# A change to a kernel

A Trainium2 kernel in raw Bass. Each change is traced through the code before it is run; then its result is given, and at the end why.

## The inputs

The reference program's inputs, by name, type and shape:

~~~text
L0_attn_x: float32 [2, 512, 256]
L0_attn_Wq: float32 [256, 256]
L0_attn_bq: float32 [256]
L0_attn_Wk: float32 [64, 256]
L0_attn_bk: float32 [64]
L0_attn_Wv: float32 [64, 256]
L0_attn_bv: float32 [64]
L0_attn_Wo: float32 [256, 256]
L0_attn_bo: float32 [256]
L0_ffn_w_gate: float32 [256, 8]
L0_ffn_w1: float32 [8, 256, 1024]
L0_ffn_w2: float32 [8, 1024, 256]
L0_c: float32 [2, 256]
L0_wmod: float32 [256, 1536]
~~~

## The kernel

This version passes the check below. Parts that the changes do not touch are left out, as marked.

~~~python
from contextlib import ExitStack
import concourse.bass as bass
from concourse import mybir
F32 = mybir.dt.float32
F32R = mybir.dt.float32r
BF16 = mybir.dt.bfloat16
I32 = mybir.dt.int32
ALU = mybir.AluOpType
ACT = mybir.ActivationFunctionType
AX_X = mybir.AxisListType.X
P = 128
def adaln_attention_moe_kernel(nc, x, c_t, wmod, wkqv_t, bkq, bv, wo_t, bo, w_gate, w1, w2,
                               rope_cos, rope_sin, rope_rot, out):
    B = c_t.shape[1]
    S, D = x.shape
    T = S // B
    HD = 8
# ... lines 18 to 21 left out
    E, _, F = w1.shape
    CAP = S // E
    DC = D // P
    NT = S // P
    TB = T // P
# ... lines 27 to 30 left out
    FAR = 4 * S
    TAGS = 4
    PARTS = 2
    COMBOS = PARTS * PARTS
    ROWS = COMBOS * HD
    ZERO_ROW = ROWS
    HALVES = 2
    BROWS = P // HALVES
    SHIFT_ROW = BROWS - PARTS
    PAIRS = G // HALVES
# ... lines 41 to 43 left out
    SCALE = float(HD) ** -0.5
    assert (P, T, TB, G, DC, CAP, NG % SLOTS) == (128, 512, 4, 4, 2, P, 0)
# ... lines 46 to 48 left out
    routed_dram = nc.dram_tensor("routed_scratch", (E * CAP, D + TAGS), F32, kind="Internal").ap()
    x1_dram = nc.dram_tensor("x1_scratch", (S, D), F32, kind="Internal").ap()
    with ExitStack() as ctx:
        def sb(name, shape, dt):
            return ctx.enter_context(nc.sbuf_tensor("sb_" + name, shape, dt))
# ... lines 54 to 56 left out
        bank = [max_pair[i // HALVES][:, i % HALVES, :] for i in range(PAIRS * HALVES)]
        bank += [ctx.enter_context(nc.psum_tensor(f"bank{i}", [P, 512], F32)) for i in range(4, 8)]
        o_bank, last_bank = bank[6], bank[7]
        EXP_BANKS, FOURTH_BANK = [4, 5, 7], 3
        B_TILES = -(-(HKV + HQ) * HD // P)
        TILE_ROWS = [min(P, (HKV + HQ) * HD - n * P) for n in range(B_TILES)] * B
        Q_ROW = HKV * HD
        V_ROW = TILE_ROWS[-1]
        assert V_ROW + HKV * HD == P and V_ROW % (P // 2) == 0
        PROJ_BANK = [4, 5, 4, 6, 7, 5]
        ROT_BANK = [7, 5, 5, 6, 7, 5]
        ROWS_BANK = [7, 6]
# ... lines 69 to 75 stand in the diff
        wbuf = sb("experts", [P, 2 * E * CHUNK], F32)
        pbuf = sb("probs", [P, 2 * G * T], F32)
        attn_at = -(-nc.sbuf_base // 32) * 32
        qx_words, kx_words = SLOTS * PAIRS * T, SLOTS * T
        sb("qk_arena", [P, qx_words + kx_words], F32)
        qx = nc.alloc_sbuf_tensor_at("sb_qx", [P, SLOTS, PAIRS, T], F32, offset=attn_at)
        kx = nc.alloc_sbuf_tensor_at("sb_kx", [P, SLOTS, T], F32, offset=attn_at + 4 * qx_words)
        late = nc.alloc_sbuf_tensor_at("sb_late", [P, qx_words + kx_words], F32, offset=attn_at)
        xres = sb("x", [P, NT, D], F32)
        vx = sb("vx", [P, NG * TB * WIDE + HD + 1], F32)
        attn = sb("attn", [P, B * DC, TB, P], F32)
        rows = sb("mod_rows", [P, 4, B, D], F32)
        osb = sb("o_sbuf", [P, T], F32)
        wo_ga = sb("wo_ga", [P, B, DC, D], F32)
        h2_cols = sb("h2_cols", [P, 2, B, DC], F32)
        wg_sb = sb("w_gate", [P, DC, P // TB], F32)
        bkq_sb = sb("bkq", [P, B_TILES], F32)
        ident = sb("ident", [P, P], F32)
        before = sb("before", [P, P], BF16)
        ones_h = sb("ones_h", [P, P], BF16)
        cT = sb("cT", [P, DC, B], F32)
        c_exp = sb("c_exp", [P, DC, B], F32)
        silu = sb("silu", [P, DC, B], F32)
        mod_scale = sb("mod_scale", [P, DC, B], F32)
        mod_shift = sb("mod_shift", [P, DC, B], F32)
        stats = sb("stats", [P, NT, 6], F32)
        meanvar = sb("meanvar", [P, NT, 2], F32)
        rstd = sb("rstd", [P, NT], F32)
        minus_half = sb("minus_half", [P, NT], F32)
        negmax = sb("negmax", [P, 2, HALVES, PAIRS, TB], F32)
        negparts = sb("negparts", [P, HALVES, PARTS, PAIRS, TB], F32)
# ... lines 107 to 116 stand in the diff
        slot_no = sb("slot_no", [P, CAP], F32)
        slot_i = sb("slot_i", [P, NT], I32)
        at = [6 * CHUNK]
        def early(words):
            at[0] += words
            assert at[0] <= 2 * E * CHUNK
# ... lines 123 to 127 left out
        b0_words = [[early(T) for _ in range(2)] for _ in range(3)]
        b0_parts = [early(PARTS * T).rearrange("p (a t) -> p a t", a=PARTS) for _ in range(3)]
        assert at[0] >= 9 * CHUNK
        b1_words = [[early(T) for _ in range(2)] for _ in range(3)]
        b1_parts = [early(PARTS * T).rearrange("p (a t) -> p a t", a=PARTS) for _ in range(3)]
# ... lines 133 to 137 left out
        place = nc.alloc_sbuf_tensor_at("sb_place", [P, PAIRS + 1, PARTS, P], F32, offset=experts_at)
# ... lines 139 to 143 left out
        xn = pbuf[:, 0:S * D // P].rearrange("p (t d) -> p t d", t=NT)
        hT = attn[:].rearrange("p a b c -> p (a b c)").rearrange("p (c s) -> p c s", c=DC)
        HALF = S * D // P
        h2_at = 2 * (E - 1) * CHUNK + HALF // B
        h2x = wbuf[:, h2_at:h2_at + NT * (D + TAGS)].rearrange("p (t d) -> p t d", t=NT)
        h2 = h2x[:, :, 0:D]
        attnT = [wbuf[:, h2_at - 2 * T:h2_at - T], wbuf[:, h2_at - T:h2_at],
                 wbuf[:, h2_at + NT * (D + TAGS):h2_at + NT * (D + TAGS) + T], pbuf[:, 2 * G * T - T:]]
        ga_bo = attnT[2].rearrange("p (b d) -> p b d", b=B)
        rows_at = h2_at + NT * (D + TAGS) + T
# ... lines 154 to 156 left out
        h2T = late[:, 0:HALF].rearrange("p (b c s) -> p b c s", b=B, c=DC)
# ... lines 158 to 164 left out
        picks = pbuf[:, E * (D + TAGS):E * (D + TAGS) + NT * CAP].rearrange("p (t s) -> p t s", t=NT)
# ... lines 166 to 184 left out
        Q_ENDS = [((n + 1) * P - Q_ROW) // HD for n in range(B_TILES - 1)] + [HQ]
# ... lines 186 to 189 left out
        ident_done, masks_done, rows_clear = sem("ident_done"), sem("masks_done"), sem("rows_clear")
# ... lines 191 to 193 left out
        stats_done = sem("stats_done")
        var_done, rstd_done, xn_done = map(sem, ("var_done", "rstd_done", "xn_done"))
        xT_done, hT_by_dve, hT_by_act = map(sem, ("xT_done", "hT_by_dve", "hT_by_act"))
        proj_done, v_turned, biased, rotated = map(
            sem, ("proj_done", "v_turned", "biased", "rotated"))
        rot_read, rot_copied, vx_done = map(sem, ("rot_read", "rot_copied", "vx_done"))
# ... lines 200 to 205 left out
        place_clear, place_done, placed = map(sem, ("place_clear", "place_done", "placed"))
# ... lines 207 to 210 left out
        xg_done = sem("xg_done")
# ... lines 212 to 214 left out
        slot_filled, slot_taken, tile_filled, tile_taken, pv_done = map(
            sem, ("slot_filled", "slot_taken", "tile_filled", "tile_taken", "pv_done"))
        neg_hi, neg_done, first_turned, first_shift = map(
            sem, ("neg_hi", "neg_done", "first_turned", "first_shift"))
        o_saved, rden_done = map(sem, ("o_saved", "rden_done"))
        h2_norm, rT_saved, gate_tagged = map(
            sem, ("h2_norm", "rT_saved", "gate_tagged"))
        w_in = [sem(f"w_in{k}") for k in range(2)]
        aT_done, aT_by_dve, aT_by_act, wo_done = map(
            sem, ("aT_done", "aT_by_dve", "aT_by_act", "wo_done"))
        var2_done, rstd2_done, h2_done, h2T_done, h2T_by_dve, h2T_by_act = map(
            sem, ("var2_done", "rstd2_done", "h2_done", "h2T_done", "h2T_by_dve", "h2T_by_act"))
        gate_pad, logits_T_done, logits_T_saved, h2_turned, h2_back = map(
            sem, ("gate_pad", "logits_T_done", "logits_T_saved", "h2_turned", "h2_back"))
        logits_done, gate_sub, gate_exp, onehot_done, count_done = map(
            sem, ("logits_done", "gate_sub", "gate_exp", "onehot_done", "count_done"))
        slots_done, scattered, rT_done = map(sem, ("slots_done", "scattered", "rT_done"))
        routed_in = [sem(f"routed_in{k}") for k in range(E)]
        w7_in, tags_done = sem("w7_in"), sem("tags_done")
        h_done, gelu_done, y_done, y_saved = map(sem, ("h_done", "gelu_done", "y_done", "y_saved"))
# ... lines 235 to 242 stand in the diff
            sem, ("token_done", "slots_clear", "gain_done", "y_scaled"))
        x1_in = [sem(f"x1_in{k}") for k in range(2)]
        y_out = [sem(f"y_out{k}") for k in range(2)]
        block = ctx.enter_context(nc.Block())
        AHEAD = TB - 1
# ... lines 248 to 273 left out
        for n in range(len(tile_no_of)):
            if n < fourth_from:
                to = EXP_BANKS[n % 3]
            else:
                to = ([FOURTH_BANK] + [EXP_BANKS[(fourth_from + k) % 3] for k in range(3)])[(n - fourth_from) % 4]
            tile_bank.append(bank[to])
            tile_before.append(last_in.get(to))
            last_in[to] = n
# ... lines 282 to 284 left out
        def _(sp):
            sp.dma_start(cT[:], c_t.rearrange("(c p) b -> p c b", p=P)).then_inc(c_in, 16)
            sp.dma_start(xres[:, 0:TB, :], x_v[:, 0:TB, :]).then_inc(x_in[0], 16)
# ... lines 288 to 297 left out
            sp.dma_start(xres[:, TB:, :], x_v[:, TB:, :]).then_inc(x_in[1], 16)
            sp.dma_start(wmod_sb[:, :, 2 * D:], wmod_v[:, :, 2 * D:]).then_inc(wmod_rest_in, 16)
            sp.dma_start(bo_sb[:], bo.rearrange("(a n) -> a n", a=1).to_broadcast([P, D])).then_inc(vo_bias_in, 16)
# ... lines 301 to 366 left out
            sp.dma_start(rows[:].rearrange("p m b d -> p (m b d)"),
                         mod_dram.rearrange("(a m) b d -> a (m b d)", a=1).to_broadcast([P, 4 * B * D])
                         ).then_inc(rows_in, 16)
            sp.dma_start(cols_rows, mod_dram.rearrange("m b (c p) -> (m b c) p", p=P)[B * DC:3 * B * DC, :]
                         ).then_inc(cols_in, 16)
            for g in range(2, NG):
                period(g)
# ... lines 374 to 380 stand in the diff
            for e in range(E):
                sp.dma_start(routed[:, e, :], routed_dram[e * CAP:(e + 1) * CAP, :]).then_inc(routed_in[e], 16)
            sp.wait_ge(first_done, 1)
            sp.dma_start(w1_sb[E - 1], w1_v[E - 1]).then_inc(w7_in, 16)
            sp.dma_start(w2_sb[E - 1], w2_v[E - 1]).then_inc(w7_in, 16)
            sp.wait_ge(x1_out, 16 * B)
        @block.gpsimd
        def _(pool):
            step = [0]
            def link(ins):
                step[0] += 1
                ins.then_inc(pool_step, 1)
                pool.wait_ge(pool_step, step[0])
            link(nc.gpsimd.memset(ident[:], 0.0))
            nc.gpsimd.affine_select(out=ident[:], in_=ident[:], compare_op=ALU.not_equal, fill=1.0,
                                    base=0, pattern=[[-1, P]], channel_multiplier=1).then_inc(ident_done, 1)
            link(nc.gpsimd.memset(minus_half[:], -0.5))
# ... lines 398 to 400 left out
            for a in range(PARTS):
                for i in range(PAIRS + 1):
                    lo = Q_ROW + i * HALVES * HD
                    source = ident[:, lo:lo + HALVES * HD].rearrange("p (h d) -> p h d", h=HALVES) if i < PAIRS else \
                        ident[:, 0:HD].unsqueeze(1).to_broadcast([P, HALVES, HD])
                    to = place[:, i, a, :].rearrange("p (h z) -> p h z", h=HALVES)[:, :, 0:ROWS].rearrange(
                        "p h (d x y) -> p h d x y", x=PARTS, y=PARTS)
                    for z in range(PARTS):
                        nc.gpsimd.tensor_copy((to[:, :, :, z, a] if i < PAIRS else to[:, :, :, a, z]).bitcast(F32R),
                                              source).then_inc(place_done, 1)
            for b in range(B):
                ts = slice(b * TB, (b + 1) * TB)
                pool.wait_ge(var_done, b + 1)
                nc.gpsimd.tensor_tensor(rstd[:, ts], rstd[:, ts], minus_half[:, ts],
                                        ALU.pow).then_inc(rstd_done, 1)
                pool.wait_ge(rstd_done, b + 1)
            link(nc.gpsimd.memset(ones_h[:], 1.0))
            nc.gpsimd.affine_select(out=before[:], in_=ones_h[:], compare_op=ALU.is_gt, fill=0.0,
                                    base=0, pattern=[[1, P]], channel_multiplier=-1).then_inc(masks_done, 1)
            pool.wait_ge(masks_done, 1)
            nc.gpsimd.iota(expert_no[:], pattern=[[0, NT], [-1, E]], base=E, channel_multiplier=0,
                           allow_small_or_imprecise_dtypes=True).then_inc(masks_done, 1)
            pool.wait_ge(masks_done, 2)
            nc.gpsimd.iota(slot_no[:], pattern=[[1, CAP]], base=0, channel_multiplier=0,
                           allow_small_or_imprecise_dtypes=True).then_inc(masks_done, 1)
            pool.wait_ge(masks_done, 3)
            pool.wait_ge(rope_in, 48)
            for n in range(1, 6):
                r = TILE_ROWS[n]
                biased_w, turned_w = (w[0:r, :] for w in tile_words[n])
                hi, lo = (tile_parts[n][0:r, a, :] for a in range(PARTS))
# ... lines 432 to 442 left out
                link(nc.gpsimd.tensor_tensor(lo, lo, hi, ALU.subtract))
# ... lines 444 to 446 left out
                b, lo, hi = n // B_TILES, (0 if n == 3 else Q_ENDS[n % B_TILES - 1]), Q_ENDS[n % B_TILES]
                pool.dma_start(q_rows(b, lo, hi), q_parts(b, lo, hi)).then_inc(qx_by_pool[n], 16)
# ... lines 449 to 454 left out
            for m in (0, 3):
                gate = rows[:, m].rearrange("p b d -> p (b d)")
                link(nc.gpsimd.tensor_scalar(sign, gate, 0.0, 2.0, ALU.is_ge, ALU.mult))
                link(nc.gpsimd.tensor_scalar(sign, sign, -1.0, None, ALU.add))
                link(nc.gpsimd.tensor_tensor(gate, gate, sign, ALU.mult))
                link(nc.gpsimd.tensor_scalar(gate, gate, GATE_MIN, None, ALU.max))
                link(nc.gpsimd.tensor_tensor(gate, gate, sign, ALU.mult))
            pool.wait_ge(wo_in, 32)
            for b in range(B):
                nc.gpsimd.tensor_tensor(wo_ga[:, b], wo_sb[:], rows[:, 0, b].unsqueeze(1).to_broadcast([P, DC, D]),
                                        ALU.mult).then_inc(wo_scaled, 1)
                pool.wait_ge(wo_scaled, b + 1)
            for b in range(B):
                link(nc.gpsimd.tensor_tensor(ga_bo[:, b], rows[:, 0, b], bo_sb[:], ALU.mult))
                for t in range(b * TB, (b + 1) * TB):
                    nc.gpsimd.tensor_tensor(xres[:, t], xres[:, t], ga_bo[:, b], ALU.add).then_inc(xg_done, 1)
                    pool.wait_ge(xg_done, t + 1)
            nc.gpsimd.memset(zeros_row[:], 0.0).then_inc(zeros_done, 1)
            pool.wait_ge(zeros_done, 1)
            link(nc.gpsimd.memset(h2x[:, :, D:], 0.0))
            nc.gpsimd.iota(h2x[:, :, D:D + 1], pattern=[[-P, NT], [0, 1]], base=FAR, channel_multiplier=-1,
                           allow_small_or_imprecise_dtypes=True).then_inc(tags_done, 1)
            pool.wait_ge(tags_done, 1)
            pool.dma_start(routed_dram.rearrange("(p e) d -> p e d", p=P),
                           zeros_row[:].unsqueeze(1).to_broadcast([P, E, D + TAGS])).then_inc(routed_zero, 16)
            for k in range(NT // 2):
                ts = slice(2 * k, 2 * k + 2)
                pool.wait_ge(var2_done, k + 1)
                nc.gpsimd.tensor_tensor(rstd[:, ts], rstd[:, ts], minus_half[:, ts],
# ... lines 484 to 494 stand in the diff
                    pool.indirect_dma_start(
                        routed_dram[:, :], bass.IndirectOffsetOnAxis(ap=slot_i[:, t:t + 1], axis=0),
                        h2x[:, t, :], None, bounds_check=E * CAP - 1, oob_is_err=False).then_inc(scattered, 16)
            pool.wait_ge(h2_done, 1)
            scatter(0)
# ... lines 500 to 526 left out
        def _(act):
            act.wait_ge(c_in, 16)
            nc.scalar.activation(c_exp[:], cT[:], ACT.Exp, scale=-1.0).then_inc(c_exp_done, 1)
            def modulate(b, c):
                act.wait_ge(mod_saved, 2)
                act.wait_ge(xT_done, 2 * b + c + 1)
                nc.scalar.activation(hT[:, c, b * T:(b + 1) * T], bank[X_BANK[2 * b + c]][:], ACT.Identity,
                                     bias=mod_shift[:, c, b:b + 1],
                                     scale=mod_scale[:, c, b:b + 1]).then_inc(hT_by_act, 1)
            def add_bias(n):
# ... lines 537 to 540 left out
                nc.scalar.activation(tile_words[n][0][0:r, :], bank[PROJ_BANK[n]][0:r, :], ACT.Identity,
                                     bias=bkq_sb[0:r, n % B_TILES:n % B_TILES + 1]).then_inc(biased, 1)
            def copy_rotated(n):
                r = TILE_ROWS[n]
                act.wait_ge(rotated, n + 1)
                nc.scalar.copy(tile_words[n][1][0:r, :], bank[ROT_BANK[n]][0:r, :]).then_inc(rot_copied, 1)
            def copy_rows(half):
# ... lines 548 to 550 left out
                if half == 0:
                    nc.scalar.copy(dst, src).then_inc(rows_copied, 1)
                else:
                    nc.scalar.activation(dst[:, 0:D], src[:, 0:D], ACT.Identity,
                                         bias=one[0:B]).then_inc(rows_copied, 1)
                    nc.scalar.copy(dst[:, D:], src[:, D:]).then_inc(rows_copied, 1)
# ... lines 557 to 567 left out
            nc.scalar.copy(turn_sign, bank[SIGN_BANK][:, 0:1]).then_inc(sign_saved, 1)
# ... lines 569 to 571 left out
            nc.scalar.activation(kx[:, 0, :].bitcast(F32R), bank[PLACE_BANK[PAIRS]][:], ACT.Identity,
                                 bias=k_ones).then_inc(first_k_in, 1)
            act.wait_ge(placed, 3)
            nc.scalar.copy(qx[:, 0, 1, :].bitcast(F32R), bank[PLACE_BANK[1]][:]).then_inc(first_k_in, 1)
# ... lines 576 to 584 left out
            nc.scalar.copy(shift_rows[:, 0, :], bank[TURN_BANK][0:PARTS * G * TB, 0:P]).then_inc(first_shift, 1)
# ... lines 586 to 589 left out
            def save_shift(g):
# ... lines 591 to 593 left out
                nc.scalar.copy(shift_rows[:, g % 2, :],
                               tile_bank[tile_no_of["shift", g]][0:PARTS * G * TB, 0:P]).then_inc(tile_taken, 1)
            def save_o(pair):
                act.wait_ge(pv_done, 2 * TB * (pair + 1))
                nc.scalar.copy(osb[:], o_bank[:]).then_inc(o_saved, 1)
            for g in range(NG):
                for j in range(TB):
                    for i in range(G):
# ... lines 602 to 605 left out
                        nc.scalar.activation(probs[:, j % 2, i, :], tile_bank[n][:], ACT.Exp,
                                             scale=SCALE).then_inc(tile_taken, 1)
                        if (j, i) == TURN_AT and g + 1 < NG:
                            save_shift(g + 1)
                        if (j, i) == (0, G - 1) and g > 0 and g % 2 == 0:
                            save_o(g // 2 - 1)
            act.wait_ge(logits_T_done, 1)
            act.wait_ge(cols_done, 1)
            nc.scalar.copy(logits_T, bank[2][:, P:2 * P]).then_inc(logits_T_saved, 1)
# ... lines 615 to 628 stand in the diff
            gate_exps(1)
            act.wait_ge(h2_turned, 1)
# ... lines 631 to 636 stand in the diff
                for k in range(2):
                    act.wait_ge(h_done, 2 * e + k + 1)
                    if e >= 2 and k == 0:
                        act.wait_ge(y_done, e - 1)
                    nc.scalar.activation(
                        gelu[:, e % 2, k * FT // 2:(k + 1) * FT // 2, :].rearrange("p f s -> p (f s)"),
                        bank[2 * (e % 2) + k][:], ACT.Gelu_apprx_tanh).then_inc(gelu_done, 1)
        @block.vector
        def _(dve):
            step = [0]
            def link(ins):
                step[0] += 1
                ins.then_inc(dve_step, 1)
                dve.wait_ge(dve_step, step[0])
            nc.vector.memset(one[:], 1.0).then_inc(consts, 1)
            nc.vector.memset(wg_sb[:].rearrange("p c e -> p (c e)"), 0.0).then_inc(gate_pad, 1)
            nc.vector.memset(place[:].rearrange("p a b c -> p (a b c)"), 0.0).then_inc(place_clear, 1)
            link(nc.vector.memset(k_ones, 0.0))
            for h in range(HALVES):
                link(nc.vector.memset(k_ones[BASE[h] + ZERO_ROW:BASE[h] + BROWS], 1.0))
            nc.vector.memset(kx[:].rearrange("p a b -> p (a b)"), 1.0).then_inc(consts, 1)
            link(nc.vector.memset(vx[:], 0.0))
# ... lines 659 to 661 left out
            link(nc.vector.tensor_scalar_add(c_exp[:], c_exp[:], 1.0))
            link(nc.vector.reciprocal(c_exp[:], c_exp[:]))
            nc.vector.tensor_tensor(silu[:], cT[:], c_exp[:], ALU.mult).then_inc(silu_done, 1)
            def row_stats(tiles):
                for t in tiles:
                    nc.vector.bn_stats(stats[:, t, :], xres[:, t, :]).then_inc(stats_done, 1)
            def norm_stats(b):
                row_stats(range(b * TB, (b + 1) * TB))
                dve.wait_ge(stats_done, TB * (b + 1))
                for t in range(b * TB, (b + 1) * TB):
                    ins = nc.vector.bn_aggr(meanvar[:, t, :], stats[:, t, :])
                link(ins)
                ts = slice(b * TB, (b + 1) * TB)
                nc.vector.tensor_scalar(rstd[:, ts], meanvar[:, ts, 1], EPS, None, ALU.add).then_inc(var_done, 1)
            def normalise(b, tiles=range(TB)):
                dve.wait_ge(rstd_done, b + 1)
                for t in [b * TB + t for t in tiles]:
                    nc.vector.tensor_scalar(xn[:, t, :], xres[:, t, :], meanvar[:, t, 0:1], rstd[:, t:t + 1],
                                            ALU.subtract, ALU.mult).then_inc(xn_done, 1)
# ... lines 681 to 689 left out
            nc.vector.tensor_scalar(hT[:, 0, 0:T], bank[X_BANK[0]][:], mod_scale[:, 0, 0:1], mod_shift[:, 0, 0:1],
                                    ALU.mult, ALU.add).then_inc(hT_by_dve, 1)
            dve.wait_ge(x_in[1], 16)
            norm_stats(1)
            def rope_split():
                biased_w, turned_w = tile_words[0]
                hi, lo = (parts_0[:, a, :] for a in range(PARTS))
# ... lines 697 to 700 left out
                nc.vector.tensor_tensor(turned_w, bank[ROT_BANK[0]][:], sin_sb, ALU.mult).then_inc(rot_read, 1)
                dve.wait_ge(rot_read, 1)
                link(nc.vector.tensor_tensor(turned_w, turned_w, cos_part, ALU.add))
                nc.vector.tensor_copy(hi.bitcast(F32R), turned_w).then_inc(split_by_dve, 1)
                dve.wait_ge(split_by_dve, 1)
                nc.vector.tensor_tensor(lo.bitcast(F32R), turned_w, hi, ALU.subtract).then_inc(split_by_dve, 1)
# ... lines 707 to 712 left out
            def take_max(g, j, i):
                n = slot_no_of["max", g, j, i]
                dve.wait_ge(slot_filled, n + 1)
                nc.vector.tensor_reduce(negmax[:, g % 2, :, i, j], max_pair[n % 2][:], AX_X, ALU.max,
                                        negate=True).then_inc(slot_taken, 1)
            def split_max(g):
# ... lines 719 to 724 left out
                hi, lo = (negparts[:, :, a].rearrange("p h i j -> p h (i j)") for a in range(PARTS))
                nc.vector.tensor_copy(hi.bitcast(F32R), whole).then_inc(neg_hi, 1)
                dve.wait_ge(neg_hi, g + 1)
                nc.vector.tensor_tensor(lo, whole, hi, ALU.subtract).then_inc(neg_done, 1)
            def norm(pair, from_bank):
                n = slot_no_of["out", pair]
                dve.wait_ge(slot_filled, n + 1)
                o = from_bank.rearrange("p (q i c) -> p q i c", q=TB, i=G)
# ... lines 733 to 735 left out
                for e in range(2):
                    u = (2 * pair + e) % SLOTS
                    last = nc.vector.tensor_tensor(
                        attn[:, pair // 2, :, u * G * HD:(u + 1) * G * HD].rearrange("p q (i d) -> p q i d", i=G),
                        o[:, :, :, e * (HD + 1):e * (HD + 1) + HD],
                        rden[:, :, :, e:e + 1].to_broadcast([P, TB, G, HD]), ALU.mult)
# ... lines 742 to 747 left out
            def period(g):
                for j in range(TB):
                    if maxima_of(g, j)[0] < NG:
                        for i in range(PAIRS):
                            take_max(*maxima_of(g, j), i)
                    if j == 0 and g + 1 < NG:
                        split_max(g + 1)
                    if j == 1 and g > 0 and g % 2 == 0:
# ... lines 756 to 772 stand in the diff
                link(nc.vector.tensor_tensor(h2[:, ts], h2[:, ts],
                                             rows[:, 2, b].unsqueeze(1).to_broadcast([P, TB, D]), ALU.mult))
                nc.vector.tensor_tensor(h2[:, ts], h2[:, ts],
                                        rows[:, 1, b].unsqueeze(1).to_broadcast([P, TB, D]),
                                        ALU.add).then_inc(h2_done, 1)
            def over_e(ap):
# ... lines 779 to 832 stand in the diff
                link(ins)
                nc.vector.tensor_scalar(rstd[:, ts], meanvar[:, ts, 1], EPS, None, ALU.add).then_inc(var2_done, 1)
# ... lines 835 to 845 stand in the diff
            nc.vector.tensor_copy(attnT[2], bank[1][:]).then_inc(aT_by_dve, 1)
            normalise_pair(1)
# ... lines 848 to 876 stand in the diff
                dve.wait_ge(routed_in[e], 16)
                nc.vector.tensor_scalar(token_of[:, e:e + 1], routed[:, e, D:D + 1], -1.0, float(FAR),
                                        ALU.mult, ALU.add).then_inc(token_done, 1)
                if e == 0:
                    return
                dve.wait_ge(rT_done, e)
                nc.vector.tensor_copy(routedT[:, :, e * CAP:(e + 1) * CAP],
                                      bank[6 + e % 2][:, 0:DC * CAP].rearrange("p (c s) -> p c s", c=DC)
# ... lines 885 to 888 left out
            for e in range(E):
# ... lines 890 to 892 left out
                nc.vector.tensor_scalar(share, rows[:, 3, 0], g0, None, ALU.mult).then_inc(gain_done, 1)
                dve.wait_ge(gain_done, 2 * e + 1)
                nc.vector.scalar_tensor_tensor(out=gain, in0=rows[:, 3, 1], scalar=g1, in1=share,
                                               op0=ALU.mult, op1=ALU.add).then_inc(gain_done, 1)
# ... lines 897 to 900 left out
                nc.vector.tensor_tensor(y_slots[:, e % 2, :], bank[4 + e % 2][:, 0:D], gain,
                                        ALU.mult).then_inc(y_saved, 1)
                dve.wait_ge(y_saved, e + 1)
                dve.wait_ge(x1_in[e % 2], 16 * (e // 2 + 1))
                nc.vector.tensor_tensor(y_slots[:, e % 2, :], y_slots[:, e % 2, :], x1_slots[:, e % 2, :],
                                        ALU.add).then_inc(y_scaled, 1)
# ... lines 907 to 909 left out
        def _(pe):
            def keep_clock(times, to=3, blocks=4):
                for _ in range(times):
                    nc.tensor.matmul(bank[to][:, 0:blocks * P].rearrange("p (t q) -> p t q", t=blocks), ident[:],
                                     ident[:].unsqueeze(1).to_broadcast([P, blocks, P]), start=True, stop=True)
            pe.wait_ge(ident_done, 1)
            keep_clock(3)
# ... lines 917 to 936 left out
            def project(n, chunks=range(DC)):
                b, r, lo = n // B_TILES, P, n % B_TILES * P
# ... lines 939 to 1041 left out
            def transpose_max(to):
                return nc.tensor.transpose(to[0:PARTS * G * TB, 0:P],
                                           negparts[:].rearrange("p h a i j -> p (h a i j)"), ident[:])
# ... lines 1045 to 1064 left out
            def transpose_o(to):
                for q in range(TB):
                    last = nc.tensor.transpose(to[:, q * P:(q + 1) * P], osb[:, q * P:(q + 1) * P], ident[:])
                return last
            def transpose_attn(k, to):
                for q in range(TB):
                    last = nc.tensor.transpose(bank[to][:, q * P:(q + 1) * P], attn[:, k, q, :], ident[:])
                last.then_inc(aT_done, 1)
            def wo_product(k, to):
                b = 2 * k // TB
                for t in range(2 * k, 2 * k + 2):
                    q = t % TB
                    for c in range(DC):
                        last = nc.tensor.matmul(bank[to][:, (t % 2) * D:(t % 2 + 1) * D],
# ... lines 1079 to 1096 stand in the diff
            def logits(b):
                for c in range(DC):
                    for t in range(TB):
                        last = nc.tensor.matmul(bank[2][32 * t:32 * (t + 1), P:2 * P], wg_sb[:, c, :],
                                                h2T[:, b, c, t * P:(t + 1) * P],
                                                start=(c == 0), stop=(c == DC - 1))
                last.then_inc(logits_T_done, 1)
            def turn_logits(b):
                pe.wait_ge(logits_T_saved, b + 1)
                nc.tensor.transpose(bank[2][:, 0:P], logits_T, ident[:]).then_inc(logits_done, 1)
            def turn_h2_back(b):
                for t in range(TB):
                    for c in range(DC):
                        at = (t % 2 * DC + c) * P
                        last = nc.tensor.transpose(bank[6 + t // 2][:, at:at + P],
                                                   h2T[:, b, c, t * P:(t + 1) * P], ident[:])
                last.then_inc(h2_turned, 1)
            def count(b):
                pe.wait_ge(onehot_done, b + 1)
                nc.tensor.matmul(bank[3][:, 0:TB * E], before[:],
                                 onehot[:, b * TB:(b + 1) * TB, :].rearrange("p t e -> p (t e)"),
                                 start=True, stop=False)
                for t in range(b * TB + TB - 1):
                    first = max(t + 1 - b * TB, 0)
                    last = nc.tensor.matmul(
                        bank[3][:, first * E:TB * E].rearrange("p (t e) -> p t e", e=E), ones_h[:],
                        onehot[:, t:t + 1, :].to_broadcast([P, TB - first, E]), start=False,
                        stop=(t == b * TB + TB - 2))
                last.then_inc(count_done, 1)
            def first_batch(piece):
                if piece == 0:
                    pe.wait_ge(slot_taken, slot_no_of["out", NG // 2 - 2] + 1)
                    pe.wait_ge(cols_in, 16)
                    nc.tensor.transpose(bank[2][:, 0:2 * B * DC], cols_rows,
                                        ident[0:2 * B * DC, 0:2 * B * DC]).then_inc(cols_done, 1)
# ... lines 1132 to 1145 left out
                elif piece == 5:
                    pe.wait_ge(x1_done, 2)
# ... lines 1148 to 1201 left out
            pe.wait_ge(biased, 6)
            pe.wait_ge(vx_done, B)
            pe.wait_ge(rows_copied, 1)
            pe.wait_ge(masks_done, 2)
            for g in range(NG):
                period(g)
# ... lines 1208 to 1249 stand in the diff
                pe.wait_ge(routed_in[e], 16)
                if e >= 3:
                    pe.wait_ge(rT_saved, e - 2)
                for c in range(DC):
                    last = nc.tensor.transpose(bank[6 + e % 2][:, c * P:(c + 1) * P],
                                               routed[:, e, c * P:(c + 1) * P], ident[:])
# ... lines 1256 to 1258 left out
            def hidden(e):
                if e == 0:
                    pe.wait_ge(first_by_dve, 1)
                    pe.wait_ge(first_by_act, 1)
# ... lines 1263 to 1268 left out
                for k in range(2):
                    for f in range(FT // 2):
                        f0 = (k * FT // 2 + f) * P
                        for c in range(DC):
                            last = nc.tensor.matmul(bank[2 * (e % 2) + k][:, f * P:(f + 1) * P],
                                                    w1_sb[e][:, c, f0:f0 + P],
                                                    routedT[:, c, e * CAP:(e + 1) * CAP],
# ... lines 1276 to 1298 left out
def kernel(L0_attn_x, L0_attn_Wq, L0_attn_bq, L0_attn_Wk, L0_attn_bk, L0_attn_Wv, L0_attn_bv, L0_attn_Wo,
# ... lines 1300 to 1307 left out
    B, T, D = a["x"].shape
    HD = 8
# ... lines 1310 to 1334 left out
~~~

## The check

Each version is built for the chip and then run in the instruction-level simulator with its race detector on. The run must end, and the outputs must be finite and agree with the reference within bounds. A version can fail by a data race, a semaphore race, a deadlock, NaN or inf, wrong values, a read of memory that it has not written, or a refusal by the build. The simulator fills memory that was never written with NaN and refuses most reads of bytes that still belong to an earlier tile. The race detector takes semaphore waits and drains, with what follows from them, as order. Queue order serves between TensorE's matmuls and transposes, except in the row-tile case below; on another engine it does not order a compute instruction's write after an earlier compute instruction's read, whatever the distance. It also counts as data races, when nothing orders them, two engines on one PSUM bank and 32-partition quadrant, reads included; two matmuls from different row tiles of one tiling mode into one bank and quadrant; and two Pool instructions in which different Q7 cores both read or both write the same 16 partitions, the cores being counted from each operand's start partition. A wait on an engine's compute instruction covers its earlier compute instructions. Most reads of SBUF or PSUM bytes last written under another tensor's name are refused, padding included.

## Change 1, to the kernel above

~~~diff
--- before.py
+++ after.py
@@ -69,7 +69,8 @@
         PLACE_BANK = [1, 7, 0]
         V_BANK = [4, 4]
         TURN_BANK, SIGN_BANK = 4, 6
-        X1_BANKS = ((4, 5), (1, 6))
+        X1_BANK = {TB: 4, TB + 1: 5, TB + 2: 1, TB + 3: 6}
+        H2_BANKS = ((0, 1), (0, 7))
         X_BANK = [0, 1, 6, 7]
         CHUNK = DC * F
         experts_at = -(-nc.sbuf_base // 32) * 32
@@ -107,10 +108,10 @@
         shift_rows = sb("shift_rows", [PARTS * G * TB, 2, P], F32)
         rden = sb("rden", [P, TB, G, 2], F32)
         expert_no = sb("expert_no", [P, NT, E], F32)
-        g_work = sb("g_work", [P, 2, NT, E], F32)
-        g_one = sb("g_one", [P, 8, NT], F32)
+        g_work = sb("g_work", [P, 3, NT, E], F32)
+        g_one = sb("g_one", [P, 7, NT], F32)
         onehot = sb("onehot", [P, NT, E], BF16)
-        gate_e, is_top = g_work[:, 0], g_work[:, 1]
+        gate_e, is_top, gate_x = g_work[:, 0], g_work[:, 1], g_work[:, 2]
         one = sb("one", [P, 1], F32)
         zeros_row = wbuf[:, 2 * E * CHUNK - (D + TAGS):]
         token_of = sb("token_of", [P, E], I32)
@@ -235,8 +236,9 @@
         x1_done, x1_written, x1_out = map(sem, ("x1_done", "x1_written", "x1_out"))
         wo_scaled, cols_in, cols_done, cols_saved = map(
             sem, ("wo_scaled", "cols_in", "cols_done", "cols_saved"))
-        slot_kept, picks_by_pool, picks_by_dve, first_by_dve, first_by_act = map(
-            sem, ("slot_kept", "picks_by_pool", "picks_by_dve", "first_by_dve", "first_by_act"))
+        picks_by_dve, first_by_dve, first_by_act = map(
+            sem, ("picks_by_dve", "first_by_dve", "first_by_act"))
+        expert_marked, x1_by_act = map(sem, ("expert_marked", "x1_by_act"))
         first_done = sem("first_done")
         exps_taken, place_taken = sem("exps_taken"), sem("place_taken")
         token_done, slots_clear, gain_done, y_scaled = map(
@@ -374,7 +376,9 @@
             x1_v = x1_dram.rearrange("(t p) d -> p t d", p=P)
             for b in range(B):
                 ts = slice(b * TB, (b + 1) * TB)
-                sp.wait_ge(x1_done, TB // 2 * (b + 1))
+                sp.wait_ge(x1_done, 2 + b)
+                if b:
+                    sp.wait_ge(x1_by_act, 1)
                 sp.dma_start(x1_v[:, ts, :], xres[:, ts, :]).then_inc(x1_written, 16)
                 sp.dma_start(out_v[:, ts, :], xres[:, ts, :]).then_inc(x1_out, 16)
             sp.wait_ge(scattered, 16 * NT)
@@ -484,11 +488,6 @@
                                         ALU.pow).then_inc(rstd2_done, 1)
                 pool.wait_ge(rstd2_done, k + 1)
             pool.wait_ge(routed_zero, 16)
-            pool.wait_ge(slot_kept, 1)
-            for t in range(TB):
-                nc.gpsimd.tensor_scalar(picks[:, t], slot_no[:], g_one[:, 7, t:t + 1], None,
-                                        ALU.is_equal).then_inc(picks_by_pool, 1)
-                pool.wait_ge(picks_by_pool, t + 1)
             def scatter(b):
                 pool.wait_ge(slots_done, b + 1)
                 for t in range(b * TB, (b + 1) * TB):
@@ -615,14 +614,18 @@
             save_o(NG // 2 - 1)
             def gate_exps(b):
                 act.wait_ge(gate_sub, b + 1)
-                e_b = gate_e[:, b * TB:(b + 1) * TB]
-                nc.scalar.activation(e_b, e_b, ACT.Exp).then_inc(gate_exp, 1)
+                ts = slice(b * TB, (b + 1) * TB)
+                nc.scalar.activation(gate_x[:, ts], gate_e[:, ts], ACT.Exp).then_inc(gate_exp, 1)
             gate_exps(0)
             act.wait_ge(aT_done, 4)
             nc.scalar.copy(attnT[3], bank[0][:]).then_inc(aT_by_act, 1)
+            act.wait_ge(h2_norm, NT)
+            for t in (TB + 2, TB + 3):
+                last = nc.scalar.copy(xres[:, t, :], bank[X1_BANK[t]][:, 0:D])
+            last.then_inc(x1_by_act, 1)
             act.wait_ge(cols_saved, 1)
             act.wait_ge(h2T_done, DC + 1)
-            nc.scalar.activation(h2T[:, 1, 0, :], bank[0][:], ACT.Identity, bias=h2_cols[:, 0, 1, 0:1],
+            nc.scalar.activation(h2T[:, 1, 0, :], bank[H2_BANKS[1][0]][:], ACT.Identity, bias=h2_cols[:, 0, 1, 0:1],
                                  scale=h2_cols[:, 1, 1, 0:1]).then_inc(h2T_by_act, 1)
             act.wait_ge(logits_T_done, 2)
             nc.scalar.copy(logits_T, bank[2][:, P:2 * P]).then_inc(logits_T_saved, 1)
@@ -631,6 +634,7 @@
             for k in range(2):
                 nc.scalar.copy(h2[:, TB + 2 * k:TB + 2 * k + 2, :],
                                bank[6 + k][:].rearrange("p (t d) -> p t d", t=2)).then_inc(h2_back, 1)
+            nc.scalar.activation(c_exp[:], cT[:], ACT.Gelu_apprx_tanh)
             act.wait_ge(first_done, 1)
             nc.scalar.copy(routedT[:, 1, 0:CAP], bank[5][:, 0:CAP]).then_inc(first_by_act, 1)
             for e in range(E):
@@ -756,17 +760,17 @@
                         norm(g // 2 - 1, max_pair[slot_no_of["out", g // 2 - 1] % 2][:, 0, :])
             for g in range(NG - 1):
                 period(g)
-            def residual(k, from_banks):
+            def residual(k, from_bank):
                 dve.wait_ge(wo_done, k + 1)
                 if k == 0:
                     dve.wait_ge(xg_done, NT)
-                n = 2 // len(from_banks)
-                for i, from_bank in enumerate(from_banks):
-                    ts = slice(2 * k + i, 2 * k + i + n)
-                    y = bank[from_bank][:, 0:n * D].rearrange("p (t d) -> p t d", t=n)
-                    last = nc.vector.tensor_tensor(xres[:, ts, :], xres[:, ts, :], y, ALU.add)
-                last.then_inc(x1_done, 1)
+                ts = slice(2 * k, 2 * k + 2)
+                nc.vector.tensor_tensor(xres[:, ts, :], xres[:, ts, :],
+                                        bank[from_bank][:].rearrange("p (t d) -> p t d", t=2), ALU.add).then_inc(x1_done, 1)
                 dve.wait_ge(x1_done, k + 1)
+            def residual_of_tile(t):
+                dve.wait_ge(wo_done, 2 + t - TB + 1)
+                return nc.vector.tensor_tensor(xres[:, t, :], xres[:, t, :], bank[X1_BANK[t]][:, 0:D], ALU.add)
             def modulate_rows(b):
                 ts = slice(b * TB, (b + 1) * TB)
                 dve.wait_ge(h2T_done, DC * (b + 1))
@@ -779,54 +783,65 @@
                 return ap.unsqueeze(2).to_broadcast([P, TB, E])
             def of_batch(b):
                 ts = slice(b * TB, (b + 1) * TB)
-                return [gate_e[:, ts], is_top[:, ts]] + [g_one[:, k, ts] for k in range(7)]
-            def start_gates(b):
-                gates, tops, top = of_batch(b)[0:3]
+                return [gate_e[:, ts], is_top[:, ts], gate_x[:, ts]] + [g_one[:, k, ts] for k in range(7)]
+            def choose(b):
+                gates, tops, _, top, _, best, _, number, _, _ = of_batch(b)
+                ts = slice(b * TB, (b + 1) * TB)
                 logits = bank[2][:, 0:P].rearrange("p (t e) -> p t e", t=TB)[:, :, 0:E]
                 dve.wait_ge(logits_done, b + 1)
                 link(nc.vector.tensor_reduce(top, logits, AX_X, ALU.max))
                 nc.vector.tensor_tensor(gates, logits, over_e(top), ALU.subtract).then_inc(gate_sub, 1)
-            def choose(b):
-                gates, tops, top, total, best, place, number, over, gate = of_batch(b)
+                dve.wait_ge(gate_sub, b + 1)
+                nc.vector.scalar_tensor_tensor(out=tops, in0=gates, scalar=0.0, in1=expert_no[:, ts],
+                                               op0=ALU.is_equal, op1=ALU.mult).then_inc(expert_marked, 1)
+                dve.wait_ge(expert_marked, b + 1)
+                link(nc.vector.tensor_reduce(best, tops, AX_X, ALU.max))
+                nc.vector.tensor_tensor(onehot[:, ts], tops, over_e(best), ALU.is_equal).then_inc(onehot_done, 1)
+                link(nc.vector.tensor_scalar(number, best, -float(CAP), float(E * CAP), ALU.mult, ALU.add))
+            def weigh(b):
+                _, _, exps, top, total, _, _, _, _, gate = of_batch(b)
                 dve.wait_ge(gate_exp, b + 1)
-                nc.vector.tensor_reduce(total, gates, AX_X, ALU.add).then_inc(exps_taken, 1)
-                nc.vector.tensor_reduce(top, gates, AX_X, ALU.max).then_inc(exps_taken, 1)
+                nc.vector.tensor_reduce(total, exps, AX_X, ALU.add).then_inc(exps_taken, 1)
+                nc.vector.tensor_reduce(top, exps, AX_X, ALU.max).then_inc(exps_taken, 1)
                 dve.wait_ge(exps_taken, 2 * b + 2)
                 link(nc.vector.reciprocal(total, total))
-                link(nc.vector.tensor_tensor(gate, top, total, ALU.mult))
-                link(nc.vector.tensor_tensor(gates, gates, over_e(total), ALU.mult))
-                link(nc.vector.tensor_tensor(tops, gates, over_e(gate), ALU.is_equal))
-                link(nc.vector.tensor_tensor(tops, tops, expert_no[:, b * TB:(b + 1) * TB], ALU.mult))
-                link(nc.vector.tensor_reduce(best, tops, AX_X, ALU.max))
-                nc.vector.tensor_tensor(onehot[:, b * TB:(b + 1) * TB], tops, over_e(best),
-                                        ALU.is_equal).then_inc(onehot_done, 1)
-                link(nc.vector.tensor_scalar(number, best, -float(CAP), float(E * CAP), ALU.mult, ALU.add))
                 dve.wait_ge(tags_done, 1)
-                nc.vector.tensor_copy(h2x[:, b * TB:(b + 1) * TB, D + 1 + b], gate).then_inc(gate_tagged, 1)
-            def place_tokens(b):
-                gates, tops, top, total, best, place, number, over, gate = of_batch(b)
+                nc.vector.tensor_tensor(h2x[:, b * TB:(b + 1) * TB, D + 1 + b], top, total,
+                                        ALU.mult).then_inc(gate_tagged, 1)
+            def number_tokens(b):
+                _, tops, _, _, _, _, place, number, _, _ = of_batch(b)
                 ts = slice(b * TB, (b + 1) * TB)
                 dve.wait_ge(count_done, b + 1)
                 counts = bank[3][:, 0:TB * E].rearrange("p (t e) -> p t e", e=E)
                 dve.wait_ge(onehot_done, b + 1)
                 link(nc.vector.tensor_tensor(tops, counts, onehot[:, ts], ALU.mult))
                 link(nc.vector.tensor_reduce(place, tops, AX_X, ALU.add))
-                nc.vector.tensor_scalar(over, place, float(CAP), float(FAR), ALU.is_ge,
-                                        ALU.mult).then_inc(place_taken, 1)
                 nc.vector.tensor_tensor(number, place, number, ALU.add).then_inc(place_taken, 1)
-                dve.wait_ge(place_taken, 2 * b + 2)
+                dve.wait_ge(place_taken, b + 1)
+            def bound_tokens(b):
+                _, _, _, _, _, _, place, number, over, _ = of_batch(b)
+                link(nc.vector.tensor_scalar(over, place, float(CAP), float(FAR), ALU.is_ge, ALU.mult))
                 dve.wait_ge(gate_tagged, b + 1)
-                nc.vector.tensor_tensor(slot_i[:, ts], number, over, ALU.add).then_inc(slots_done, 1)
-                nc.vector.tensor_tensor(g_one[:, 7, ts], number, over, ALU.add).then_inc(slot_kept, 1)
+                nc.vector.tensor_tensor(slot_i[:, b * TB:(b + 1) * TB], number, over, ALU.add).then_inc(slots_done, 1)
+            def pick(lo, hi):
+                number = g_one[:, 4, lo:hi]
+                nc.vector.tensor_tensor(picks[:, lo:hi], number.unsqueeze(2).to_broadcast([P, hi - lo, CAP]),
+                                        slot_no[:].unsqueeze(1).to_broadcast([P, hi - lo, CAP]),
+                                        ALU.is_equal).then_inc(picks_by_dve, 1)
             for c in range(DC):
                 dve.wait_ge(aT_done, c + 1)
                 nc.vector.tensor_copy(attnT[c], bank[c][:]).then_inc(aT_by_dve, 1)
             dve.wait_ge(cols_done, 1)
             nc.vector.tensor_copy(h2_cols[:].rearrange("p a b c -> p (a b c)"),
                                   bank[2][:, 0:2 * B * DC]).then_inc(cols_saved, 1)
+            def x1_rows(t):
+                return bank[X1_BANK[t]][:, 0:D] if t >= TB + 2 else xres[:, t, :]
             def norm_pair(k):
                 ts = slice(2 * k, 2 * k + 2)
-                row_stats(range(2 * k, 2 * k + 2))
+                for t in range(2 * k, 2 * k + 2):
+                    if t >= TB + 2:
+                        dve.wait_ge(wo_done, 2 + t - TB + 1)
+                    nc.vector.bn_stats(stats[:, t, :], x1_rows(t)).then_inc(stats_done, 1)
                 dve.wait_ge(stats_done, NT + 2 * (k + 1))
                 for t in range(2 * k, 2 * k + 2):
                     ins = nc.vector.bn_aggr(meanvar[:, t, :], stats[:, t, :])
@@ -835,11 +850,11 @@
             def normalise_pair(k):
                 dve.wait_ge(rstd2_done, k + 1)
                 for t in range(2 * k, 2 * k + 2):
-                    nc.vector.tensor_scalar(h2[:, t, :], xres[:, t, :], meanvar[:, t, 0:1], rstd[:, t:t + 1],
+                    nc.vector.tensor_scalar(h2[:, t, :], x1_rows(t), meanvar[:, t, 0:1], rstd[:, t:t + 1],
                                             ALU.subtract, ALU.mult).then_inc(h2_norm, 1)
-            residual(0, [2])
+            residual(0, 2)
             norm_pair(0)
-            residual(1, [0])
+            residual(1, 0)
             norm_pair(1)
             normalise_pair(0)
             dve.wait_ge(aT_done, 3)
@@ -848,29 +863,33 @@
             dve.wait_ge(cols_saved, 1)
             def modulate_columns(b, c):
                 dve.wait_ge(h2T_done, DC * b + c + 1)
-                nc.vector.tensor_scalar(h2T[:, b, c, :], bank[c][:], h2_cols[:, 1, b, c:c + 1],
+                nc.vector.tensor_scalar(h2T[:, b, c, :], bank[H2_BANKS[b][c]][:], h2_cols[:, 1, b, c:c + 1],
                                         h2_cols[:, 0, b, c:c + 1], ALU.mult, ALU.add).then_inc(h2T_by_dve, 1)
             for c in range(DC):
                 modulate_columns(0, c)
             modulate_rows(0)
-            start_gates(0)
+            choose(0)
             norm(NG // 2 - 1, last_bank)
-            choose(0)
-            residual(2, X1_BANKS[0])
+            weigh(0)
+            number_tokens(0)
+            bound_tokens(0)
+            residual_of_tile(TB)
+            residual_of_tile(TB + 1).then_inc(x1_done, 1)
+            dve.wait_ge(x1_done, 3)
             norm_pair(2)
-            residual(3, X1_BANKS[1])
             norm_pair(3)
             normalise_pair(2)
-            place_tokens(0)
             normalise_pair(3)
             modulate_columns(1, 1)
-            start_gates(1)
+            dve.wait_ge(masks_done, 3)
+            pick(0, TB)
             choose(1)
-            place_tokens(1)
-            dve.wait_ge(slot_kept, 2)
-            nc.vector.tensor_tensor(picks[:, TB:], g_one[:, 7, TB:].unsqueeze(2).to_broadcast([P, TB, CAP]),
-                                    slot_no[:].unsqueeze(1).to_broadcast([P, TB, CAP]),
-                                    ALU.is_equal).then_inc(picks_by_dve, 1)
+            weigh(1)
+            number_tokens(1)
+            pick(TB, TB + 1)
+            bound_tokens(1)
+            for t in range(TB + 1, NT):
+                pick(t, t + 1)
             dve.wait_ge(first_done, 1)
             nc.vector.tensor_copy(routedT[:, 0, 0:CAP], bank[4][:, 0:CAP]).then_inc(first_by_dve, 1)
             def take_routed(e):
@@ -1079,18 +1098,16 @@
                                                 attnT[DC * b + c][:, q * P:(q + 1) * P], wo_ga[:, b, c, :],
                                                 start=(c == 0), stop=(c == DC - 1))
                 last.then_inc(wo_done, 1)
-            def wo_half(k, banks, c):
-                b = 2 * k // TB
-                for t in range(2):
-                    q = (2 * k + t) % TB
-                    last = nc.tensor.matmul(bank[banks[t]][:, 0:D], attnT[DC * b + c][:, q * P:(q + 1) * P],
-                                            wo_ga[:, b, c, :], start=(c == 0), stop=(c == DC - 1))
-                return last
+            def wo_tile(t, c):
+                return nc.tensor.matmul(bank[X1_BANK[t]][:, 0:D], attnT[DC + c][:, (t - TB) * P:(t - TB + 1) * P],
+                                        wo_ga[:, 1, c, :], start=(c == 0), stop=(c == DC - 1))
+            def add_residual(t):
+                nc.tensor.matmul(bank[X1_BANK[t]][:, 0:D], ident[:], xres[:, t, :], start=False, stop=False)
             def transpose_h2(b):
                 for t in range(TB):
                     pe.wait_ge(h2_norm, TB * b + t + 1)
                     for c in range(DC):
-                        last = nc.tensor.transpose(bank[c][:, t * P:(t + 1) * P],
+                        last = nc.tensor.transpose(bank[H2_BANKS[b][c]][:, t * P:(t + 1) * P],
                                                    h2[:, TB * b + t, c * P:(c + 1) * P], ident[:])
                         if t == TB - 1:
                             last.then_inc(h2T_done, 1)
@@ -1208,42 +1225,47 @@
             values(NG - 1, TB - 1)
             pe.wait_ge(tile_taken, exps_taken_to(NG - 1, TB - 1))
             turn_logits(0)
-            wo_half(2, X1_BANKS[0], 0)
+            wo_tile(TB, 0)
             pe.wait_ge(o_saved, NG // 2)
             transpose_o(last_bank).then_inc(slot_filled, 1)
-            wo_half(3, X1_BANKS[1], 0)
+            wo_tile(TB + 1, 0)
+            count(0)
+            wo_tile(TB + 2, 0)
             pe.wait_ge(slot_taken, slot_no_of["out", NG // 2 - 1] + 1)
             transpose_attn(3, 0)
+            wo_tile(TB + 3, 0)
+            pe.wait_ge(xg_done, NT)
             pe.wait_ge(aT_by_act, 1)
-            for k in range(2):
-                wo_half(2 + k, X1_BANKS[k], 1).then_inc(wo_done, 1)
-            count(0)
+            for t in range(TB, NT):
+                if t >= TB + 2:
+                    add_residual(t)
+                wo_tile(t, 1).then_inc(wo_done, 1)
             keep_clock(2, to=0)
             pe.wait_ge(var2_done, NT // 2)
             keep_clock(2, to=0)
             transpose_h2(1)
-            keep_clock(1, to=7)
+            pe.wait_ge(gate_sub, 1)
+            keep_clock(1, to=2)
             pe.wait_ge(h2T_by_act, 1)
             pe.wait_ge(h2T_by_dve, DC + 1)
-            pe.wait_ge(gate_sub, 1)
             logits(1)
             turn_logits(1)
-            pe.wait_ge(x1_done, NT // 2)
+            pe.wait_ge(x1_by_act, 1)
             turn_h2_back(1)
             def pick_first(b):
-                for c in range(DC):
-                    for t in range(b * TB, (b + 1) * TB):
+                for t in range(b * TB, (b + 1) * TB):
+                    pe.wait_ge(picks_by_dve, max(t - TB, -1) + 2)
+                    for c in range(DC):
                         last = nc.tensor.matmul(bank[4 + c][:, 0:CAP], h2[:, t, c * P:(c + 1) * P],
                                                 picks[:, t, :], start=(t == 0), stop=(t == NT - 1))
                 return last
-            pe.wait_ge(picks_by_pool, TB)
             pe.wait_ge(h2_done, 1)
+            pe.wait_ge(h2_norm, NT)
             pick_first(0)
             pe.wait_ge(gate_sub, 2)
             pe.wait_ge(slots_done, 1)
             count(1)
             keep_clock(2, to=0)
-            pe.wait_ge(picks_by_dve, 1)
             pe.wait_ge(h2_back, 2)
             pick_first(1).then_inc(first_done, 1)
             def transpose_routed(e):
~~~

### Trace

1. Hunks in order.
- X1_BANK maps tiles 4, 5, 6, 7 to banks 4, 5, 1, 6. H2_BANKS is (0,1) for batch 0 and (0,7) for batch 1.
- g_work gains a third plane, gate_x; g_one drops to 7 planes.
- slot_kept and picks_by_pool go; expert_marked and x1_by_act come.
- SP waits x1_done 2+b, plus x1_by_act 1 for b=1.
- Pool loses its picks loop.
- ACT writes exps to gate_x, copies banks 1 and 6 into xres tiles 6 and 7, reads bank H2_BANKS[1][0], and gains a Gelu into c_exp.
- DVE: residual is split per tile for 4 and 5; gate work becomes choose, weigh, number_tokens, bound_tokens and pick.
- x1_rows reads PSUM for tiles 6 and 7.
- PE: wo_tile, add_residual, an earlier count(0), a clock matmul in bank 2, and waits per picked tile.

2. wo_done arithmetic. `wo_product` gives 1 and 2. The loop `for t in range(TB, NT)` gives 3, 4, 5, 6 for tiles 4 to 7. DVE waits `2 + t - TB + 1`: t=4 gives 3, t=5 gives 4, t=6 gives 5, t=7 gives 6. Each matches the tile.

3. Accumulation in banks 1 and 6. wo_tile(6,0) starts bank 1, wo_tile(7,0) starts bank 6. Does another start=True fall in either bank before the group ends? Between them come `transpose_attn(3, 0)` (bank 0) and writes to banks 4 and 5. The Trainium skill's PSUM page says a first-flag matmul clears its own 2 KiB bank only, so the sums survive. add_residual computes ident.T @ xres[t], which is xres[t], [128,256] into [128,256]. xres is final there: `pe.wait_ge(xg_done, NT)` precedes it.

4. Are banks free when the wo_tile starts arrive? Banks 4, 5 and 7 are exp tiles, released by `pe.wait_ge(tile_taken, ...)`. Bank 6 is o_bank, read by save_o; `pe.wait_ge(o_saved, NG // 2)` comes first. For bank 1, modulate_columns(0,1) reads it. DVE runs that before choose(0), and count(0), which precedes wo_tile(6,0), waits onehot_done 1 from choose(0). That closes it, and it also covers the attnT[2] copy earlier on DVE.

5. count(0) now comes earlier, into bank 3. ACT may have read bank 3 as the fourth exp bank; tile_taken covers all exps. Max reads there end within the periods on DVE, and onehot_done follows them. Does anything overwrite bank 3 before number_tokens(0)? The printed clock calls use banks 0 and 2; count(1) waits slots_done 1. No.
Is there a cycle? count(0) needs choose(0), which needs logits_done 1 from turn_logits(0), issued earlier. DVE's next norm needs transpose_o, also before count(0). No cycle.

6. Bank 0 and bank 7. transpose_h2(1) writes 0 and 7. Bank 7 was read by the last norm, and PE waited slot_taken. ACT read bank 0 for attnT[3], and PE waited aT_by_act 1. h2T_done reaches 3 for c=0 and 4 for c=1: ACT waits 3 and reads bank 0 while PE writes bank 7; DVE waits DC*1+1+1 = 4 and reads bank 7. Disjoint banks.
turn_h2_back writes 6 and 7: bank 7 was released by h2T_by_dve 3, bank 6 by `pe.wait_ge(x1_by_act, 1)`.

7. Clock matmul in bank 2. Readers are the logits_T copy (turn_logits(0) waited logits_T_saved 1) and choose(0)'s two reads, the first linked and the second raising gate_sub. PE waits gate_sub 1 before `keep_clock(1, to=2)`. logits(1) then restarts its columns and turn_logits(1) rewrites 0:128.

8. Tiles 6 and 7 of x1. DVE reads banks 1 and 6 in bn_stats and in normalise. ACT waits h2_norm 8, raised by the last normalise, so ACT and DVE never share those banks at once. ACT's overwrite of xres[6:8] against PE's read: DVE waited wo_done 6 before h2_norm 8, and PE matmuls complete in order, so that read is finished. SP waits x1_done 3 (from tile 5, covering tile 4) and x1_by_act 1. x1_done totals 1, 2, 3; the printed PE wait is only 2.
A deadlock? ACT's h2_norm 8 needs PE's aT_by_act 1, raised just before on ACT, and Pool's rstd2_done 4. Pool's loop needs only var2_done. It progresses.

9. choose. of_batch yields ten entries; the ten-name unpack puts top at g0, best at g2, place at g3, number at g4, over at g5. gates holds logits minus maximum, exactly 0 at the top, and expert_no is E−e. tops is E−e there, best the largest, number = CAP·e. expert_no is ready: PE waited masks_done 2 long before logits_done. The wait on expert_marked orders the reduce. tops is overwritten in number_tokens only after onehot_done.

10. weigh. It rewrites top after gate_sub was waited, so that earlier read is over. total and top are covered by exps_taken 2 and then 4; the reciprocal is linked. The gate goes to h2x column D+1+b after tags_done. gate_x is written by ACT for the same ts before gate_exp. ACT's read of gate_e meets no later DVE write of that slice.

11. pick uses number without over. Does that pick a dropped token? For expert 0 with place ≥ 128, number ≥ 128 and misses slots 0..127; for e ≥ 1, number ≥ 128 always. The picks are the same as before. number is settled: place_taken is now one per batch and waited at b+1. In bound_tokens, `over` is linked and slot_i follows gate_tagged.

12. Pick counts. DVE raises 1 for tiles 0..3, then 2, 3, 4, 5 for tiles 4..7. PE waits max(t−4,−1)+2: t=0..3 gives 1, t=4 gives 2, t=7 gives 5. slot_no is guarded by `dve.wait_ge(masks_done, 3)`. picks lies at pbuf words 2080..3104, once probs; the DVE write follows h2T_done 4, later than all PE value matmuls.
Banks 4 and 5 were read by residual_of_tile; `pe.wait_ge(h2_norm, NT)` closes that. PE's wait on pick 1 needs nothing from PE after turn_logits(1), and choose(1) comes after that pick.

13. Removed Pool waits. scatter(0) still waits h2_done and slots_done, the latter after the gate tag. Lines after scatter(0) are left out and not judged.

14. ACT's Gelu into c_exp. Its last DVE use fed silu, whose projections ACT has waited on many times over; cT was loaded under c_in. The result is not read in the printed lines. bn_stats, tensor_scalar and the ACT copy reading fp32 PSUM are legal, one PSUM input each. Growth is 256−32 = 224 bytes.

15. Nothing open remains. The riskiest new access is ACT's copy of banks 1 and 6 over xres[6:8]; `act.wait_ge(h2_norm, NT)`, with wo_done 6 behind it, closes it, and x1_by_act guards the reuse of bank 6 and the SP store. The forecast is a pass, with some doubt left to the omitted lines.

Verdict before the run: it passes the check (chance of passing: 85 in 100).

### Result

The version passed the check. It also gave the right result on a Trainium2 chip.

## Why change 1 passed

A near version failed with a data race:

~~~text
PsumBankConflict: PSUM bank conflict (core 0): PE WRITE(max_pair0) and the earlier Activation READ(max_pair0) both use PSUM bank 1, partitions 0-31, and nothing orders them: the earlier instruction is Activation instruction #304 and engine PE is only synchronized with Activation instructions through #303.
Prior Instruction I-1250 : ACT TensorCopy wait:S[h2_norm]>=8 out=[dt.float32@sb_x_set+1536:[[2048, 128], [1, 256]]] in=[dt.float32@max_pair0_set+512:[[1024, 128], [1, 256]]] 
[cut]
~~~

From that version to this one:

~~~diff
--- before.py
+++ after.py
@@ -1245,8 +1245,8 @@
             keep_clock(2, to=0)
             transpose_h2(1)
-            keep_clock(1, to=1)
+            pe.wait_ge(gate_sub, 1)
+            keep_clock(1, to=2)
             pe.wait_ge(h2T_by_act, 1)
             pe.wait_ge(h2T_by_dve, DC + 1)
-            pe.wait_ge(gate_sub, 1)
             logits(1)
             turn_logits(1)
~~~

The easiest place to break is the clock filler after `transpose_h2(1)`. ACT's `act.wait_ge(h2_norm, NT)` releases its copies of banks 1 and 6 into `xres`. The same value of `h2_norm`, 8, releases PE's last transposes, so PE's next write can run beside those copies.

The near version put `keep_clock(1, to=1)` there. Its message names that pair: a PE write of `max_pair0` against ACT's copy, I-1250, waiting `h2_norm`>=8, both in bank 1, partitions 0-31. PE was synchronized with ACT only through #303, and the copy is #304.

The passing version sends the filler to bank 2, with `pe.wait_ge(gate_sub, 1)` moved ahead of it. That wait covers `choose(0)`: its reduce is linked, and its subtract, the last read of those logits, raises `gate_sub`. The batch 0 `logits_T` copy was already covered by `logits_T_saved`. ACT's copies are joined right after the filler by `pe.wait_ge(h2T_by_act, 1)`, which a later ACT instruction raises, and again by `pe.wait_ge(x1_by_act, 1)`, before `turn_h2_back(1)` writes bank 6 and before `hidden(0)` writes bank 1.

The deciding rule is the checker's, stated in the message: two engines on one bank and quadrant need an order. The Trainium skill's PSUM page makes the same overlap a hardware error. The near version on a chip: not run.

The trace in hindsight. The forecast was right. Step 7 decided it: it tied the filler in bank 2 to `gate_sub` 1, after both reads in `choose(0)`. Step 8 rightly kept DVE and ACT apart in banks 1 and 6 through `h2_norm` 8.

One false wording, in step 5: "The printed clock calls use banks 0 and 2". The printed `keep_clock(3)` takes the default `to=3`, bank 3; it runs at the start, long before `count(0)`, so the conclusion stands.

Step 15 names `x1_by_act` for bank 6 and the store only; the same wait also guards bank 1 for `hidden(0)`. The doubt kept for left-out lines is settled by the pass and the correct chip result.

To carry over. When a change makes another engine read a PSUM bank later than before, check every following TensorE write to that bank, clock-keeping matmuls included, for a wait on that reader; a wait on the event that released the reader does not show that its read is done.
